# A change to a kernel

A Trainium2 kernel in Tile for eight cores. Each change is traced through the code before it is run; then its result is given, and at the end why.

## The inputs

From the reference program:

~~~python
kernel_name = 'mk_conv_preact_d2_conv_nchw32_r2_8fecf5'
~~~

The reference program's inputs, by name, type and shape, before any split over the cores:

~~~text
x: bfloat16 [8, 32, 192, 192]
L0_conv_w_off: bfloat16 [64, 32, 3, 3]
L0_conv_b_off: bfloat16 [64]
L0_conv_w_dcn: bfloat16 [32, 32, 3, 3]
L0_conv_b_dcn: bfloat16 [32]
L1_conv_w1: bfloat16 [32, 64]
L1_conv_b1: bfloat16 [64]
L1_conv_w2: bfloat16 [64, 288]
L1_conv_b2: bfloat16 [288]
~~~

## The kernel

This version passes the check below. Parts that the changes do not touch are left out, as marked.

~~~python
import contextlib
import ml_dtypes
import numpy as np
from concourse import mybir
import concourse.bass as bass
from concourse.libnrt import PhysicalAddress, get_dma_mask_from_physical, logical_to_physical_core_id
BF = mybir.dt.bfloat16
F32 = mybir.dt.float32
A = mybir.AluOpType
AF = mybir.ActivationFunctionType
AX = mybir.AxisListType
BR = 25
W = 192
WP = 194
SHIFT = 92
CH = [(0, 5)] + [(5 + 4 * i, 4) for i in range(5)]
XG = [(2 * i, 2) for i in range(5)] + [(10, 1), (11, 1), (12, 1)]
ORDER = [5, 0, 1, 2, 3, 4]
SG = [(2 * i, 2) for i in range(10)] + [(20, 1), (21, 2), (23, 2)]
HW = W * W
def input_shard_spec():
    return {"x": (("core_a", "core_b"), None, None, None)}
def _const_tables():
# ... lines 24 to 28 left out
    for rt in range(2):
# ... lines 30 to 40 left out
    for rt in range(2):
# ... lines 42 to 50 left out
    cb = np.concatenate([a.reshape(128, -1) for a in (ie, perm, idn, mk)], axis=1).astype(ml_dtypes.bfloat16)
    cf = np.concatenate([gm, cm], axis=1)
    return cf, cb
def _core_tables():
    t = np.zeros((8, 128, 96), np.float32)
    p = np.arange(128)
    for pid in range(8):
# ... lines 58 to 62 left out
        for pp in range(128):
            rt, par = pp // 64, (pp // 32) % 2
# ... lines 65 to 87 left out
def kernel(tc, ins, outs):
# ... lines 89 to 91 left out
    V, S, G, T = nc.vector, nc.scalar, nc.gpsimd, nc.tensor
    cf_np, cb_np = _const_tables()
    cf_d = nc.inline_tensor(cf_np, name="cf_tab")
    cb_d = nc.inline_tensor(cb_np, name="cb_tab")
    ct_d = nc.inline_tensor(_core_tables(), name="core_tab")
    NCB = cb_np.shape[1]
    land = nc.dram_tensor("land", [8, 32, W, W], BF)
    pid = nc.partition_id()
    R0 = (pid % 2) * SHIFT
    with contextlib.ExitStack() as es:
        const = es.enter_context(tc.tile_pool(name="const", bufs=1))
        big = es.enter_context(tc.tile_pool(name="big", bufs=1))
        big2 = es.enter_context(tc.tile_pool(name="big2", bufs=2))
        small = es.enter_context(tc.tile_pool(name="small", bufs=2))
        psO = es.enter_context(tc.tile_pool(name="psO", bufs=2, space=bass.MemoryType.PSUM))
        psS = es.enter_context(tc.tile_pool(name="psS", bufs=1, space=bass.MemoryType.PSUM))
        psC = es.enter_context(tc.tile_pool(name="psC", bufs=1, space=bass.MemoryType.PSUM))
        setup_cm = tc.tile_pool(name="setup", bufs=1)
# ... lines 110 to 113 left out
        def load_xe(w):
            xe = big2.tile([128, 27, W], BF, name="xe")
            xe_t.append(xe)
            for (lo, hi) in ((-1, 14), (14, 26)):
                for b in range(4):
                    a0, a1 = max(lo, 0 if b == 0 else lo), (min(hi, 25) if b == 3 else hi)
                    nc.sync.dma_start(out=xe[b * 32:(b + 1) * 32, a0 + 1:a1 + 1, :], in_=x[w][:, bass.ds(R0 + 25 * b + a0, a1 - a0), :])
        XC = {}
        for ci, (r0, n) in enumerate(CH):
            for w in range(2):
                if ci == 5 or w == 0:
                    XC[w, ci] = big.tile([128, 4, n, WP], BF, name="xc%d_%d" % (ci, w))
                else:
                    XC[w, ci] = XC[0, ci]
        def load_xw(w, ci):
            r0, n = CH[ci]
            t = XC[w, ci]
            for b in range(4):
                for d in range(3):
                    lo, hi = r0, r0 + n
                    if d == 0 and b == 0 and lo == 0:
                        lo = 1
                    if d == 2 and b == 3 and hi == 25:
                        hi = 24
                    nc.sync.dma_start(out=t[d * 32:(d + 1) * 32, b, lo - r0:hi - r0, 1:193],
# ... lines 139 to 164 stand in the diff
            load_xw(0, ci)
        load_xw(1, 5)
        GM, CM = cf[:, 0:128], cf[:, 128:256]
        o = 0
        IE = cb[:, o:o + 256]; o += 256
        PERM = cb[0:64, o:o + 64]; o += 64
        IDN = cb[:, o:o + 32]; o += 32
        MK = cb[:, o:o + 384]; o += 384
        DXM = big.tile([128, 23, WP], BF, name="DXM")
        DXYM = big.tile([128, 22, WP], BF, name="DXYM")
        DYM = big.tile([128, 22, W], BF, name="DYM")
        D5 = [(big.tile([128, 6, WP], BF, name="DX5_%d" % w), big.tile([128, 5, WP], BF, name="DXY5_%d" % w),
# ... lines 177 to 189 stand in the diff
        M0, M5 = ct[:, 32:33], ct[:, 32 + 24:32 + 25]
# ... lines 191 to 196 stand in the diff
            mine = small.tile([128, 2], F32, name="mine")
            if w == 0:
                act_sums(xe, a, 0, 14, 7)
                act_sums(xe, a, 1, 21, 4)
                NG = 7
                st = small.tile([128, NG, 2, 3], F32, name="st")
                for gi, (r0, n) in enumerate(SG[:NG]):
                    V.bn_stats(st[:, gi, :, :].rearrange("p a b -> p (a b)"), xe[:, r0 + 1:r0 + 1 + n, :].rearrange("p r w -> p (r w)"))
                s1 = small.tile([128, 3, NG * 2], F32, name="s1")
                mk1, mkc = msk["a"][:, 0:NG], msk["ac"][:, 0:NG]
                sv = s1[:].rearrange("p a (g h) -> p a g h", h=2)
                V.tensor_tensor(out=sv[:, 0], in0=st[:, :, :, 1], in1=mkc, op=A.mult)
                V.tensor_tensor(out=sv[:, 1], in0=sv[:, 0], in1=st[:, :, :, 1], op=A.mult)
                V.tensor_tensor(out=sv[:, 2], in0=st[:, :, :, 2], in1=mk1, op=A.mult)
                V.tensor_tensor(out=s1[:, 1, :], in0=s1[:, 1, :], in1=s1[:, 2, :], op=A.add)
                V.tensor_reduce(out=mine[:], in_=s1[:, 0:2, :], axis=AX.X, op=A.add)
                V.tensor_tensor(out=mine[:], in0=mine[:], in1=a[:, :, 0], op=A.add)
                V.scalar_tensor_tensor(out=mine[:], in0=a[:, :, 1], scalar=M5, in1=mine[:], op0=A.mult, op1=A.add)
# ... lines 215 to 224 stand in the diff
            S.copy(xe[96:128, 26, :], xe[96:128, 24, :])
        def exchange(mine, nm):
            every = small.tile([128, 8, 2], F32, name="every" + nm, bufs=1)
            with tc.collective(replica_groups=[list(range(8))], shared_outs=[every[:]], sems=1) as cc:
                cc.remote_dma_broadcast_einops(every[:], mine[:], remote_sem=cc.sems[0], repeat="R p f -> S p R f")
                cc.wait_inc(cc.sems[0], 16, acquire=[every[:]])
            return every
        def total(every):
            tmp = small.tile([128, 8, 2], F32, name="ex_tmp")
            V.tensor_tensor(out=tmp[:], in0=every[:], in1=ct[:, 0:16].rearrange("p (r f) -> p r f", f=2), op=A.mult)
            tot = small.tile([128, 2], F32, name="ex_tot")
            V.tensor_reduce(out=tot[:], in_=tmp[:].rearrange("p r f -> p f r"), axis=AX.X, op=A.add)
            return tot
        I32 = mybir.dt.int32
        def moments(pg, n):
            me = small.tile([128, 2], F32, name="me")
            V.tensor_scalar(out=me[:], in0=pg, scalar1=1.0 / n, scalar2=None, op0=A.mult)
            nm2 = small.tile([128, 1], F32, name="nm2")
            V.scalar_tensor_tensor(out=nm2[:], in0=me[:, 0:1], scalar=me[:, 0:1], in1=me[:, 1:2], op0=A.mult, op1=A.subtract)
            var = small.tile([128, 1], F32, name="var")
            V.tensor_scalar(out=var[:], in0=nm2[:], scalar1=-1.0, scalar2=1e-5, op0=A.mult, op1=A.add)
            rstd = small.tile([128, 1], F32, name="rstd")
            V.tensor_scalar(out=rstd[:].bitcast(I32), in0=var[:].bitcast(I32), scalar1=1, scalar2=None, op0=A.logical_shift_right)
            V.tensor_scalar(out=rstd[:].bitcast(I32), in0=rstd[:].bitcast(I32), scalar1=-1, scalar2=0x5F3759DF, op0=A.mult, op1=A.add)
            nt = small.tile([128, 1], F32, name="nt")
            for _ in range(3):
                V.tensor_scalar(out=nt[:], in0=rstd[:], scalar1=var[:, 0:1], scalar2=rstd[:, 0:1], op0=A.mult, op1=A.mult)
                V.tensor_scalar(out=nt[:], in0=nt[:], scalar1=-0.5, scalar2=1.5, op0=A.mult, op1=A.add)
                V.tensor_scalar(out=rstd[:], in0=rstd[:], scalar1=nt[:, 0:1], scalar2=None, op0=A.mult)
            mb = small.tile([128, 1], BF, name="mb")
            S.copy(mb[:], me[:, 0:1])
            mf = small.tile([128, 1], F32, name="mf")
            S.copy(mf[:], mb[:])
            return me, rstd, mb, mf
        def fill(eng, dst, val, shape):
            p0, p1 = shape[0]
            f = shape[1]
            if f[0] == 2:
# ... lines 263 to 269 stand in the diff
            T.matmul(pg[:, 0, 0:2], lhsT=GM, rhs=tot[:], start=True, stop=True)
            yield
            me, rstd, mb, mf = moments(pg[:, 0, 0:2], 2.0 * HW)
            Wo = small.tile([96, 3, 64], BF, name="Wo")
            V.tensor_scalar(out=Wo[:], in0=Wo0[:], scalar1=rstd[0:96, 0:1], scalar2=None, op0=A.mult)
            Wd = small.tile([128, 2, 3, 64], BF, name="Wd")
            V.tensor_scalar(out=Wd[:], in0=Wd0[:], scalar1=rstd[:, 0:1], scalar2=None, op0=A.mult)
            yield
            pb = psum_small()
            for b in range(4):
                for xy in range(2):
                    for kw in range(3):
                        T.matmul(pb[b * 32:(b + 1) * 32, 0, xy:xy + 1], lhsT=Wo[:, kw, xy * 32:(xy + 1) * 32], rhs=mb[0:96, :], start=kw == 0, stop=kw == 2)
            for rt in range(2):
                for i in range(6):
                    T.matmul(pb[rt * 64:(rt + 1) * 64, 1, 0:1], lhsT=Wd[0:64, i // 3, i % 3, :], rhs=mb[0:64, :], start=i == 0, stop=i == 5)
            yield
            bo = small.tile([128, 2], F32, name="bo")
            V.tensor_tensor(out=bo[:], in0=b12[:, 0:2], in1=pb[:, 0, 0:2], op=A.subtract)
            V.tensor_scalar(out=bo[:], in0=bo[:], scalar1=0.5, scalar2=None, op0=A.mult)
            bd = small.tile([128, 1], F32, name="bd")
            V.tensor_tensor(out=bd[:], in0=b12[:, 2:3], in1=pb[:, 1, 0:1], op=A.subtract)
            NORM[w] = (Wo, Wd, bo, bd, mf)
        def pads_x(w, ci):
# ... lines 294 to 307 stand in the diff
                return dx, dxy, dy, 20, 21
            return DXM, DXYM, DYM, -1, 0
        def diffs(w, ci, E):
            r0, n = CH[ci]
            dx, dxy, dy, bx, by = dtiles(w, ci)
            xe = xe_t[w]
            lo = {0: -1, 5: 20}.get(ci, r0 + 1)
            lo2 = {0: 0, 5: 21}.get(ci, r0 + 1)
            hi = r0 + n + 1
            E.tensor_tensor(out=dx[:, lo - bx:hi - bx, 2:193], in0=xe[:, lo + 1:hi + 1, 0:191], in1=xe[:, lo + 1:hi + 1, 1:192], op=A.subtract)
            E.tensor_scalar(out=dx[:, lo - bx:hi - bx, 1:194:192], in0=dx[:, lo - bx:hi - bx, 2:193:190], scalar1=-1.0, scalar2=None, op0=A.mult)
            E.tensor_tensor(out=dxy[:, lo2 - by:hi - by, 1:194], in0=dx[:, lo2 - 1 - bx:hi - 1 - bx, 1:194], in1=dx[:, lo2 - bx:hi - bx, 1:194], op=A.subtract)
            E.tensor_tensor(out=dy[:, lo2 - by:hi - by, :], in0=xe[:, lo2:hi, :], in1=xe[:, lo2 + 1:hi + 1, :], op=A.subtract)
# ... lines 321 to 327 stand in the diff
                    po = psO.tile([128, 2, 512], F32, name="po")
                    for h0 in range(0, m, 2):
                        hn = min(2, m - h0)
                        for kw in range(3):
                            for b in range(4):
                                T.matmul(po[b * 32:(b + 1) * 32, h0 // 2, 0:hn * W], lhsT=Wo[:, kw, xy * 32:(xy + 1) * 32],
                                         rhs=t[0:96, b, a0 + h0:a0 + h0 + hn, kw:kw + W], start=kw == 0, stop=kw == 2)
                    o0 = a0 * W
                    if m == 1:
                        S.activation(out=th[xy][:, 0, o0:o0 + W], in_=po[:, 0, 0:W], func=AF.Tanh, bias=bo[:, xy:xy + 1], scale=0.5)
                    else:
                        S.activation(out=th[xy][:, 0, o0:o0 + 4 * W].rearrange("p (a b) -> p a b", a=2), in_=po[:, :, 0:2 * W], func=AF.Tanh, bias=bo[:, xy:xy + 1], scale=0.5)
            return th
        def v3(ap):
            return ap.rearrange("p (r w) -> p r w", w=W)
        def sample(w, ci, th):
            r0, n = CH[ci]
            N = n * W
            dx, dxy, dy, bx, by = dtiles(w, ci)
            rx, ry = r0 - bx, r0 - by
            P2, Y2 = th
            for D2 in th:
                V.tensor_scalar(out=D2[:, 1, 0:N], in0=D2[:, 0, 0:N], scalar1=0.5, scalar2=0.0, op0=A.mult, op1=A.min)
                V.tensor_scalar(out=D2[:, 0, 0:N], in0=D2[:, 0, 0:N], scalar1=0.5, scalar2=0.0, op0=A.mult, op1=A.max)
            g = chk.tile([128, 2, 2, 5 * W], BF, name="g", bufs=1)
            for rs in range(2):
                for s in range(2):
                    V.tensor_tensor(out=v3(g[:, rs, s, 0:N]), in0=v3(P2[:, s, 0:N]), in1=dxy[:, ry + rs:ry + rs + n, 1 + s:193 + s], op=A.mult)
            yield
            V.tensor_tensor(out=g[:, :, 0, 0:N], in0=g[:, :, 0, 0:N], in1=g[:, :, 1, 0:N], op=A.add)
            for rs in range(2):
                V.tensor_tensor(out=g[:, rs, 0, 0:N], in0=g[:, rs, 0, 0:N], in1=dy[:, ry + rs:ry + rs + n, :].rearrange("p r w -> p (r w)"), op=A.add)
            a = chk.tile([128, 2, 5 * W], BF, name="a", bufs=1)
            for s in range(2):
                V.tensor_tensor(out=v3(a[:, s, 0:N]), in0=v3(P2[:, s, 0:N]), in1=dx[:, rx:rx + n, 1 + s:193 + s], op=A.mult)
            b = chk.tile([128, 2, 5 * W], BF, name="b", bufs=1)
            V.tensor_tensor(out=b[:, :, 0:N], in0=g[:, :, 0, 0:N], in1=Y2[:, :, 0:N], op=A.mult)
            yield a, b
        def gather(w, ci, a, b):
            xe = xe_t[w]
            r0, n = CH[ci]
            groups = [(r0, 0, 2 * ci + 1)] if ci else [(-1, -1, 0), (1, 1, 1)]
            for (ro, l0, pr) in groups:
# ... lines 371 to 376 left out
                for si, (t, par) in enumerate(seq):
                    for rt in range(2):
                        sl = slice(rt * 64, (rt + 1) * 64)
# ... lines 380 to 388 left out
                else:
                    S.copy(st_t[:, :, pr:pr + 2, 1:193], ps[:, :, 0:2 * W].rearrange("p a (r w) -> p a r w", w=W))
        def halos(w):
            mf = NORM[w][4]
            cp = S.copy
            cp(st_t[32:64, :, 13, 1:193], st_t[64:96, :, 0, 1:193])
            cp(st_t[96:128, 0, 13, 1:193], st_t[0:32, 1, 0, 1:193])
            cp(st_t[0:32, :, 13, 1:193], st_t[96:128, :, 1, 1:193])
            cp(st_t[64:96, 0, 13, 1:193], st_t[32:64, 1, 1, 1:193])
            fill(S, st_t[64:128, 1, 13, :], mf, ((64, 128), (2, WP)))
            cp(st_t[96:128, :, 0, 1:193], st_t[0:32, :, 12, 1:193])
            cp(st_t[32:64, 1, 0, 1:193], st_t[64:96, 0, 12, 1:193])
            fill(S, st_t[32:64, 0, 0, :], mf, ((32, 64), (2, WP)))
        ACC = {}
        def conv2(w, gi):
            Wo, Wd, bo, bd, mf = NORM[w]
            x1 = x1_t[w]
            acc = ACC[w]
            p0, n = XG[gi]
            pc = psC.tile([128, 2, 512], F32, name="psc")
            t = XC[w, min(p0 // 2, 5)]
            q0 = CH[min(p0 // 2, 5)][0]
            for par in ((1, 0) if p0 == 12 else (0,)):
                for k in (1, 0):
                    for rt in range(2):
                        b = 2 * rt + k
                        if p0 < 12:
                            for pr in range(2):
                                sl = 2 * p0 + pr + 1 - q0
                                T.matmul(pc[rt * 64 + pr * 32:rt * 64 + pr * 32 + 32, k, 0:n * W], lhsT=IDN[0:32, :], rhs=t[0:32, b, sl:sl + 2 * n - 1:2, 1:193], start=True, stop=False)
                        else:
                            g = 32 + 32 * par
                            T.matmul(pc[rt * 64 + par * 32:rt * 64 + par * 32 + 32, k, 0:W], lhsT=IDN[g:g + 32, :], rhs=t[g:g + 32, b, 24 - q0, 1:193], start=True, stop=False)
            for d in range(2):
                for kw in range(3):
                    for k in range(2):
                        for rt in range(2):
                            T.matmul(pc[rt * 64:(rt + 1) * 64, k, 0:n * W], lhsT=Wd[k * 64:(k + 1) * 64, d, kw, :],
                                     rhs=st_t[k * 64:(k + 1) * 64, rt, p0 + d:p0 + d + n, kw:kw + W], start=False, stop=d == 1 and kw == 2)
            for ks in ([slice(0, 2)] if 1 <= gi <= 4 else [slice(0, 1), slice(1, 2)]):
                nk, k = ks.stop - ks.start, ks.start
                S.activation(out=x1[:, ks, p0 + 1:p0 + 1 + n, 1:193], in_=pc[:, ks, 0:n * W].rearrange("p k (r w) -> p k r w", w=W), func=AF.Identity, bias=bd[:, 0:1], scale=1.0, accum_out=acc[:, 0, gi, k:k + 1])
# ... lines 431 to 443 stand in the diff
            yield
            tot = total(every)
            pg = psum_small()
            T.matmul(pg[:, 0, 0:2], lhsT=GM, rhs=tot[:], start=True, stop=True)
            T.matmul(pg[:, 0, 2:3], lhsT=CM, rhs=tot[:, 0:1], start=True, stop=True)
            yield
            chm = small.tile([128, 1], F32, name="chm")
            V.tensor_scalar(out=chm[:], in0=pg[:, 0, 2:3], scalar1=1.0 / HW, scalar2=None, op0=A.mult)
            me, rstd, mb, mf = moments(pg[:, 0, 0:2], 2.0 * HW)
            pooled = small.tile([128, 1], F32, name="pooled")
            V.tensor_scalar(out=pooled[:], in0=chm[:], scalar1=me[:, 0:1], scalar2=rstd[:, 0:1], op0=A.subtract, op1=A.mult)
            ph = psum_small()
            T.matmul(ph[0:64, 0, 0:1], lhsT=w1f[:], rhs=pooled[0:32, :], start=True, stop=True)
            fill(S, x1[:, :, :, 0:194:193].rearrange("p a b c -> p (a b) c"), mf, ((0, 128), (3, 28, 2)))
# ... lines 458 to 464 stand in the diff
                T.matmul(pk[:, 0, t:t + 1], lhsT=w2f[:, t, :, :].rearrange("h g c -> h (g c)"), rhs=hdn[:], start=True, stop=True)
            yield
            ks = small.tile([128, 9], F32, name="ks")
            V.tensor_tensor(out=ks[:], in0=pk[:, 0, 0:9], in1=b12[:, 3:12], op=A.add)
            V.tensor_scalar(out=ks[:], in0=ks[:], scalar1=rstd[:, 0:1], scalar2=None, op0=A.mult)
            ksum = small.tile([128, 1], F32, name="ksum")
            V.tensor_reduce(out=ksum[:], in_=ks[:], axis=AX.X, op=A.add)
            bw = small.tile([128, 1], F32, name="bw")
            V.tensor_scalar(out=bw[:], in0=ksum[:], scalar1=mf[:, 0:1], scalar2=-1.0, op0=A.mult, op1=A.mult)
            V.tensor_scalar(out=ks[:, 4:5], in0=ks[:, 4:5], scalar1=1.0, scalar2=None, op0=A.add)
            Ww = small.tile([128, 2, 3, 64], BF, name="Ww")
            MK3 = MK.rearrange("p (h d o) -> p h d o", h=3, d=2)
            tw = small.tile([128, 2, 64], F32, name="tw")
            for kw in range(3):
                V.tensor_scalar(out=tw[:], in0=MK3[:, 0], scalar1=ks[:, kw:kw + 1], scalar2=None, op0=A.mult)
# ... lines 480 to 516 stand in the diff
            r = SHIFT * q + 25 * b + lo
# ... lines 518 to 556 stand in the diff
                ACC[w] = small.tile([128, 2, 8, 2], F32, name="acc")
                G.memset(ACC[w][:], 0.0)
                G.memset(x1_t[w][0:32, :, 0, :], 0.0)
                G.memset(x1_t[w][64:96, :, 0, :], 0.0)
            diffs(0, 5, V)
            b12b = setup.tile([32, 12], F32, name="b12b")
            G.tensor_copy(b12b[:], bb[:])
            G.tensor_copy(b1f[:], b1b[:])
            G.tensor_copy(w1f[:], w1b[:])
            for g in range(4):
                G.tensor_copy(w2f[:, :, g, :], w2b[:].rearrange("h (c t) -> h t c", t=9))
            won = setup.tile([64, 9, 32], BF, name="won")
            S.copy(won[:], wn_o[:].rearrange("o (c t) -> o t c", t=9))
            wdn = setup.tile([32, 9, 4, 32], BF, name="wdn")
            for g in range(4):
                S.copy(wdn[:, :, g, :], wn_d[:].rearrange("o (c t) -> o t c", t=9))
            pw = psO.tile([128, 2, 512], F32, name="po")
            for kh in range(3):
                for kw in range(3):
                    T.matmul(pw[kh * 32:(kh + 1) * 32, 0, kw * 64:(kw + 1) * 64], lhsT=won[:, kh * 3 + kw, :], rhs=PERM, start=True, stop=True)
            S.copy(Wo0[:], pw[0:96, 0, 0:192].rearrange("p (k o) -> p k o", k=3))
            pw2 = psO.tile([128, 2, 512], F32, name="po")
            for t in range(9):
                T.matmul(pw2[:, 0, t * 32:(t + 1) * 32], lhsT=wdn[:, t, :, :].rearrange("o g c -> o (g c)"), rhs=IDN[0:32, :], start=True, stop=True)
            WT = pw2[:, 0, 0:288].rearrange("p (a b o) -> p a b o", a=3, b=3)
            for g in range(4):
                for (pin, d, po, kh) in ((0, 0, 0, 1), (0, 0, 1, 0), (1, 0, 0, 0), (0, 1, 1, 2), (1, 1, 0, 2), (1, 1, 1, 1)):
                    if pin == g % 2:
                        S.copy(Wd0[g * 32:(g + 1) * 32, d, :, po * 32:(po + 1) * 32], WT[g * 32:(g + 1) * 32, kh, :, :])
            pbb = psO.tile([128, 2, 512], F32, name="po")
            T.matmul(pbb[:, 0, 0:12], lhsT=CM[0:32, :], rhs=b12b[:], start=True, stop=True)
            S.copy(b12[:], pbb[:, 0, 0:12])
            setup_cm.__exit__(None, None, None)
            chk = es.enter_context(tc.tile_pool(name="chk", bufs=2))
            diffs(0, 0, G)
            tot = total(every)
# ... lines 593 to 664 stand in the diff
                for _ in g:
# ... lines 666 to 673 stand in the diff
~~~

## The check

Each version is built for the chip and then run in the instruction-level simulator with its race detector on. The run must end, and the outputs must be finite and agree with the reference within bounds. A version can fail by a data race, a semaphore race, a deadlock, NaN or inf, wrong values, a read of memory that it has not written, or a refusal by the build. The simulator fills memory that was never written with NaN and refuses most reads of bytes that still belong to an earlier tile. Tile gives a tile its slot at its first write; tiles of one tag take their slots in the order in which the code first writes them, while other ready work may be reordered; a deadlock over slots is found when the kernel is built. The race detector takes semaphore waits and drains, with what follows from them, as order. Queue order serves between TensorE's matmuls and transposes, except in the row-tile case below; on another engine it does not order a compute instruction's write after an earlier compute instruction's read, whatever the distance. It also counts as data races, when nothing orders them, two engines on one PSUM bank and 32-partition quadrant, reads included; two matmuls from different row tiles of one tiling mode into one bank and quadrant; and two Pool instructions in which different Q7 cores both read or both write the same 16 partitions, the cores being counted from each operand's start partition. A wait on an engine's compute instruction covers its earlier compute instructions. Most reads of SBUF or PSUM bytes last written under another tensor's name are refused, padding included.

## Change 1, to the kernel above

~~~diff
--- before.py
+++ after.py
@@ -139,26 +139,26 @@
                                       in_=x[w][:, bass.ds(R0 + 25 * b + lo + d - 1, hi - lo), :])
         load_xe(0)
         ct = const.tile([128, 96], F32, name="ct")
-        S.dma_start(out=ct[:], in_=ct_d[bass.ds(nc.scalar.partition_id(), 1)].rearrange("a p f -> (a p) f"))
+        nc.sync.dma_start(out=ct[:], in_=ct_d[bass.ds(nc.sync.partition_id(), 1)].rearrange("a p f -> (a p) f"))
         cf = const.tile([128, 256], F32, name="cf")
-        S.dma_start(out=cf[:], in_=cf_d[:, :])
+        nc.sync.dma_start(out=cf[:], in_=cf_d[:, :])
         cb = const.tile([128, NCB], BF, name="cb")
-        S.dma_start(out=cb[:], in_=cb_d[:, :])
+        nc.sync.dma_start(out=cb[:], in_=cb_d[:, :])
         wn_o = setup.tile([64, 288], BF, name="wn_o")
-        S.dma_start(out=wn_o[:], in_=ins["L0_conv_w_off"].rearrange("o c a b -> o (c a b)"))
+        nc.sync.dma_start(out=wn_o[:], in_=ins["L0_conv_w_off"].rearrange("o c a b -> o (c a b)"))
         wn_d = setup.tile([32, 288], BF, name="wn_d")
-        S.dma_start(out=wn_d[:], in_=ins["L0_conv_w_dcn"].rearrange("o c a b -> o (c a b)"))
+        nc.sync.dma_start(out=wn_d[:], in_=ins["L0_conv_w_dcn"].rearrange("o c a b -> o (c a b)"))
         load_xw(0, 5)
         bb = setup.tile([32, 12], BF, name="bb")
-        S.dma_start(out=bb[:, 0:2], in_=ins["L0_conv_b_off"].rearrange("(c t) -> c t", t=2))
-        S.dma_start(out=bb[:, 2:3], in_=ins["L0_conv_b_dcn"].rearrange("(c t) -> c t", t=1))
-        S.dma_start(out=bb[:, 3:12], in_=ins["L1_conv_b2"].rearrange("(c t) -> c t", t=9))
+        nc.sync.dma_start(out=bb[:, 0:2], in_=ins["L0_conv_b_off"].rearrange("(c t) -> c t", t=2))
+        nc.sync.dma_start(out=bb[:, 2:3], in_=ins["L0_conv_b_dcn"].rearrange("(c t) -> c t", t=1))
+        nc.sync.dma_start(out=bb[:, 3:12], in_=ins["L1_conv_b2"].rearrange("(c t) -> c t", t=9))
         w1b = setup.tile([32, 64], BF, name="w1b")
-        S.dma_start(out=w1b[:], in_=ins["L1_conv_w1"][:, :])
+        nc.sync.dma_start(out=w1b[:], in_=ins["L1_conv_w1"][:, :])
         w2b = setup.tile([64, 288], BF, name="w2b")
-        S.dma_start(out=w2b[:], in_=ins["L1_conv_w2"][:, :])
+        nc.sync.dma_start(out=w2b[:], in_=ins["L1_conv_w2"][:, :])
         b1b = setup.tile([64, 1], BF, name="b1b")
-        S.dma_start(out=b1b[:], in_=ins["L1_conv_b1"].rearrange("(p o) -> p o", o=1))
+        nc.sync.dma_start(out=b1b[:], in_=ins["L1_conv_b1"].rearrange("(p o) -> p o", o=1))
         load_xw(0, 0)
         load_xe(1)
         for ci in (1, 2, 3, 4):
@@ -177,13 +177,13 @@
                big.tile([128, 5, W], BF, name="DY5_%d" % w)) for w in range(2)]
         st_t = big.tile([128, 2, 14, WP], BF, name="S")
         x1_t = [big.tile([128, 2, 14, WP], BF, name="x1_%d" % w) for w in range(2)]
-        ot = big.tile([128, 2, 14, W], BF, name="ot")
+        ot = big.tile([128, 2, 2, 8, W], BF, name="ot")
         junk = big.tile([128, 9 * W], BF, name="junk")
         zt = const.tile([128, 200], BF, name="zt")
         b12 = const.tile([128, 12], F32, name="b12")
         b1f = const.tile([64, 1], F32, name="b1f")
         w1f = const.tile([32, 64], F32, name="w1f")
-        w2f = const.tile([64, 9, 4, 32], F32, name="w2f")
+        w2f = const.tile([64, 9, 4, 32], BF, name="w2f")
         Wo0 = const.tile([96, 3, 64], BF, name="Wo0")
         Wd0 = const.tile([128, 2, 3, 64], BF, name="Wd0")
         msk = {"a": ct[:, 32:58].rearrange("p (g h) -> p g h", h=2), "ac": ct[:, 58:84].rearrange("p (g h) -> p g h", h=2)}
@@ -191,6 +191,7 @@
         def act_sums(xe, a, i, r0, n):
             S.activation(out=junk[:, 0:n * W], in_=xe[:, r0 + 1:r0 + 1 + n, :].rearrange("p r w -> p (r w)"), func=AF.Identity, accum_out=a[:, 0, i:i + 1])
             S.activation(out=junk[:, 0:n * W], in_=xe[:, r0 + 1:r0 + 1 + n, :].rearrange("p r w -> p (r w)"), func=AF.Square, accum_out=a[:, 1, i:i + 1])
+        MINE = []
         def stats_first(w):
             xe = xe_t[w]
             a = small.tile([128, 2, 4], F32, name="asum")
@@ -215,10 +216,11 @@
             else:
                 for i, (r0, n) in enumerate(((0, 4), (4, 8), (12, 9), (21, 4))):
                     act_sums(xe, a, i, r0, n)
+                    yield
                 V.tensor_tensor(out=mine[:], in0=a[:, :, 1], in1=a[:, :, 2], op=A.add)
                 V.scalar_tensor_tensor(out=mine[:], in0=a[:, :, 0], scalar=M0, in1=mine[:], op0=A.mult, op1=A.add)
                 V.scalar_tensor_tensor(out=mine[:], in0=a[:, :, 3], scalar=M5, in1=mine[:], op0=A.mult, op1=A.add)
-            return mine
+            MINE.append(mine)
         def edge_rows(w):
             xe = xe_t[w]
             S.copy(xe[0:32, 0, :], xe[0:32, 2, :])
@@ -263,7 +265,10 @@
                 src = zt[p0:p1, 0:f[1]]
             else:
                 src = zt[p0:p1, 0:f[1] * f[2]].rearrange("p (a b) -> p a b", b=f[2])
-            S.activation(out=dst, in_=src, func=AF.Identity, bias=val[p0:p1, 0:1], scale=1.0)
+            if eng is S:
+                S.activation(out=dst, in_=src, func=AF.Identity, bias=val[p0:p1, 0:1], scale=1.0)
+            else:
+                eng.tensor_scalar(out=dst, in0=src, scalar1=val[p0:p1, 0:1], scalar2=None, op0=A.add)
         NORM = {}
         def fold_first(w, tot):
             pg = psum_small()
@@ -294,14 +299,14 @@
             mf = NORM[w][4]
             r0, n = CH[ci]
             t = XC[w, ci]
-            fill(S, t[0:96, :, :, 0:194:193].rearrange("p a b c -> p (a b) c"), mf, ((0, 96), (3, 4 * n, 2)))
+            fill(G, t[0:96, :, :, 0:194:193].rearrange("p a b c -> p (a b) c"), mf, ((0, 96), (3, 4 * n, 2)))
             if ci == 0:
-                fill(S, t[0:32, 0, 0, :], mf, ((0, 32), (2, WP)))
+                fill(G, t[0:32, 0, 0, :], mf, ((0, 32), (2, WP)))
             if ci == 5:
-                fill(S, t[64:96, 3, n - 1, :], mf, ((64, 96), (2, WP)))
+                fill(G, t[64:96, 3, n - 1, :], mf, ((64, 96), (2, WP)))
         def pads_s(w):
             mf = NORM[w][4]
-            fill(S, st_t[:, :, :, 0:194:193].rearrange("p a b c -> p (a b) c"), mf, ((0, 128), (3, 28, 2)))
+            fill(G, st_t[:, :, :, 0:194:193].rearrange("p a b c -> p (a b) c"), mf, ((0, 128), (3, 28, 2)))
         def dtiles(w, ci):
             if ci == 5:
                 dx, dxy, dy = D5[w]
@@ -321,7 +326,7 @@
         def offsets(w, ci):
             Wo, Wd, bo, bd, mf = NORM[w]
             r0, n = CH[ci]
-            th = [chk.tile([128, 2, 5 * W], BF, name="P2"), chk.tile([128, 2, 5 * W], BF, name="Y2")]
+            th = [chk.tile([128, 2, 5 * W], BF, name="P2", bufs=3), chk.tile([128, 2, 5 * W], BF, name="Y2", bufs=3)]
             t = XC[w, ci]
             for xy in range(2):
                 for (a0, m) in ([(0, 4)] if n == 4 else [(0, 1), (1, 4)]):
@@ -431,13 +436,20 @@
                 S.activation(out=junk[:, 0:nk * n * W].rearrange("p (k f) -> p k f", k=nk), in_=pc[:, ks, 0:n * W], func=AF.Square, bias=bd[:, 0:1], scale=1.0, accum_out=acc[:, 1, gi, k:k + 1])
         AFTER = {5: [6], 0: [0, 7], 1: [1], 2: [2], 3: [3], 4: [4, 5]}
         KER = {}
+        CC = []
+        every_b = const.tile([128, 8, 2], F32, name="every_b")
         def dynamic(w):
             x1, acc = x1_t[w], ACC[w]
             m2 = small.tile([128, 2, 16], F32, name="m2")
             V.tensor_tensor(out=m2[:], in0=acc[:].rearrange("p s g k -> p s (g k)"), in1=ct[:, None, 16:32].broadcast_to([128, 2, 16]), op=A.mult)
             mine2 = small.tile([128, 2], F32, name="mine2")
             V.tensor_reduce(out=mine2[:], in_=m2[:], axis=AX.X, op=A.add)
-            every = exchange(mine2, "b%d" % w)
+            if w == 0:
+                every = exchange(mine2, "b0")
+            else:
+                every = every_b
+                CC[0].remote_dma_broadcast_einops(every[:], mine2[:], remote_sem=CC[0].sems[4], repeat="R p f -> S p R f")
+                CC[0].wait_inc(CC[0].sems[4], 16, acquire=[every[:]])
             S.copy(x1[32:64, 1, 0, 1:193], x1[0:32, 0, 13, 1:193])
             S.copy(x1[96:128, 1, 0, 1:193], x1[64:96, 0, 13, 1:193])
             S.copy(x1[96:128, 0, 0, 1:193], x1[0:32, 1, 13, 1:193])
@@ -458,7 +470,7 @@
             fill(S, x1[32:64, 0, 0, :], mf, ((32, 64), (2, WP)))
             fill(S, x1[96:128, 1, 13, :], mf, ((96, 128), (2, WP)))
             yield
-            hdn = small.tile([64, 1], F32, name="hdn")
+            hdn = small.tile([64, 1], BF, name="hdn")
             V.tensor_scalar(out=hdn[:], in0=ph[0:64, 0, 0:1], scalar1=b1f[:, 0:1], scalar2=0.0, op0=A.add, op1=A.max)
             pk = psum_small()
             for t in range(9):
@@ -480,37 +492,36 @@
                 V.scalar_tensor_tensor(out=tw[:], in0=MK3[:, 1], scalar=ks[:, 3 + kw:4 + kw], in1=tw[:], op0=A.mult, op1=A.add)
                 V.scalar_tensor_tensor(out=Ww[:, :, kw, :], in0=MK3[:, 2], scalar=ks[:, 6 + kw:7 + kw], in1=tw[:], op0=A.mult, op1=A.add)
             KER[w] = (Ww, bw)
-        def depthwise(w, i, eng):
+        def depthwise(w, k, i0, eng):
             Ww, bw = KER[w]
             x1 = x1_t[w]
-            pc = psO.tile([128, 2, 512], F32, name="po")
             for po in range(2):
+                pc = psO.tile([128, 2, 512], F32, name="po")
                 for d in range(2):
                     for kw in range(3):
-                        for k in range(2):
-                            for h in range(2):
-                                for rt in range(2):
-                                    c = k * 64 + h * 32
-                                    j = i + 6 * h
-                                    T.matmul(pc[c:c + 32, rt, po * W:(po + 1) * W], lhsT=Ww[rt * 64:(rt + 1) * 64, d, kw, po * 32:(po + 1) * 32],
-                                             rhs=x1[rt * 64:(rt + 1) * 64, k, j + d, kw:kw + W], start=d == 0 and kw == 0, stop=d == 1 and kw == 2)
-            ov = ot[:, :, 2 * i:2 * i + 2, :].rearrange("p a r w -> p a (r w)")
-            if eng is S:
-                S.activation(out=ov, in_=pc[:, :, 0:2 * W], func=AF.Identity, bias=bw[:, 0:1], scale=1.0)
-            else:
-                V.tensor_scalar(out=ov, in0=pc[:, :, 0:2 * W], scalar1=bw[:, 0:1], scalar2=None, op0=A.add)
-        def pieces(q):
+                        for t in range(4):
+                            for rt in range(2):
+                                j = 3 * t + i0 + d
+                                T.matmul(pc[t * 32:(t + 1) * 32, rt, 0:2 * W], lhsT=Ww[rt * 64:(rt + 1) * 64, d, kw, po * 32:(po + 1) * 32],
+                                         rhs=x1[rt * 64:(rt + 1) * 64, k, j:j + 2, kw:kw + W], start=d == 0 and kw == 0, stop=d == 1 and kw == 2)
+                ov = ot[:, k, :, 2 * i0 + po:2 * i0 + po + 3:2, :]
+                iv = pc[:, :, 0:2 * W].rearrange("p a (r w) -> p a r w", w=W)
+                if eng is S or po == 0:
+                    S.activation(out=ov, in_=iv, func=AF.Identity, bias=bw[:, 0:1], scale=1.0)
+                else:
+                    V.tensor_scalar(out=ov, in0=iv, scalar1=bw[:, 0:1], scalar2=None, op0=A.add)
+        def pieces(q, k):
             res = []
             for rt in range(2):
-                for k in range(2):
-                    b = 2 * rt + k
-                    for h in range(2):
-                        lo, hi = (0, 13) if h == 0 else (13, 25)
-                        if q == 0 and b == 3:
-                            hi = min(hi, 21)
-                        if q == 1 and b == 0:
-                            lo = max(lo, 4)
-                        res.append((b, k * 64 + h * 32, rt, lo, hi - lo, lo + 1 - 12 * h))
+                b = 2 * rt + k
+                for t in range(4):
+                    lo, hi = 6 * t, 6 * t + (7 if t == 3 else 6)
+                    if q == 0 and b == 3:
+                        hi = min(hi, 21)
+                    if q == 1 and b == 0:
+                        lo = max(lo, 4)
+                    if lo < hi:
+                        res.append((b, t * 32, rt, lo, hi - lo, lo + 1 - 6 * t))
             return res
         def dst_of(base, img, q, pc):
             b, p0, rt, lo, n, sl = pc
@@ -518,39 +529,45 @@
             return base[img][:, r:r + n, :].rearrange("c r w -> c (r w)")
         def src_of(pc):
             b, p0, rt, lo, n, sl = pc
-            return ot[p0:p0 + 32, rt, sl:sl + n, :].rearrange("p r w -> p (r w)")
-        def ship(w):
-            with tc.collective(replica_groups=[list(range(8))], shared_outs=[land[:]], sems=1, alternate_barrier_sems=True) as cc:
-                for arm in tc.SwitchCoreId([mybir.EngineType.Pool, mybir.EngineType.SP], n=128):
-                    rank = arm.logical % 8
-                    if rank != 0:
-                        dp = logical_to_physical_core_id(arm.logical - rank, arm.node_id_4, trn_type="TRN2")
-                        pa = PhysicalAddress.from_phys(dp, node_id=arm.node_id_4)
-                        mask = get_dma_mask_from_physical(arm.pa.phys, dp)
-                        for pcx in pieces(rank % 2):
-                            cc.remote_dma(dst_of(land, 2 * (rank // 2) + w, rank % 2, pcx), src_of(pcx), remote_sem=cc.sems[0], pid=pa.pnc, routing_id=pa.rid, dma_engine_mask=mask)
-                    else:
-                        cc.wait_entry_barrier(synchronizes=[land[:]])
-                        for pcx in pieces(0):
-                            nc.sync.dma_start(out=dst_of(out, w, 0, pcx), in_=src_of(pcx))
-                yield
-                for arm in tc.SwitchCoreId([mybir.EngineType.Pool, mybir.EngineType.SP], n=128):
-                    rank = arm.logical % 8
-                    if rank == 0:
-                        tot_inc = 0
-                        for r in range(1, 8):
-                            sp = logical_to_physical_core_id(arm.logical + r, arm.node_id_4, trn_type="TRN2")
-                            tot_inc += bin(get_dma_mask_from_physical(sp, arm.pa.phys)).count("1") * len(pieces(r % 2))
-                        cc.wait_inc(cc.sems[0], tot_inc, acquire=[land[:]])
-                        for r in range(1, 8):
-                            im, q = 2 * (r // 2) + w, r % 2
-                            rows = slice(0, 96) if q == 0 else slice(96, 192)
-                            nc.sync.dma_start(out=out[im][:, rows, :], in_=land[im][:, rows, :])
+            return ot[p0:p0 + 32, b % 2, rt, sl:sl + n, :].rearrange("p r w -> p (r w)")
+        def send(w, k):
+            cc = CC[0]
+            for arm in tc.SwitchCoreId([mybir.EngineType.Pool, mybir.EngineType.SP], n=128):
+                rank = arm.logical % 8
+                if rank != 0:
+                    dp = logical_to_physical_core_id(arm.logical - rank, arm.node_id_4, trn_type="TRN2")
+                    pa = PhysicalAddress.from_phys(dp, node_id=arm.node_id_4)
+                    mask = get_dma_mask_from_physical(arm.pa.phys, dp)
+                    for pcx in pieces(rank % 2, k):
+                        cc.remote_dma(dst_of(land, 2 * (rank // 2) + w, rank % 2, pcx), src_of(pcx), remote_sem=cc.sems[2 * w + k], pid=pa.pnc, routing_id=pa.rid, dma_engine_mask=mask)
+                else:
+                    cc.wait_entry_barrier(synchronizes=[land[:]])
+                    for pcx in pieces(0, k):
+                        nc.sync.dma_start(out=dst_of(out, w, 0, pcx), in_=src_of(pcx))
+        def store(w, k):
+            cc = CC[0]
+            for arm in tc.SwitchCoreId([mybir.EngineType.Pool, mybir.EngineType.SP], n=128):
+                rank = arm.logical % 8
+                if rank == 0:
+                    tot_inc = 0
+                    for r in range(1, 8):
+                        sp = logical_to_physical_core_id(arm.logical + r, arm.node_id_4, trn_type="TRN2")
+                        tot_inc += bin(get_dma_mask_from_physical(sp, arm.pa.phys)).count("1") * len(pieces(r % 2, k))
+                    cc.wait_inc(cc.sems[2 * w + k], tot_inc, acquire=[land[:]])
+                    for r in range(1, 8):
+                        im, q = 2 * (r // 2) + w, r % 2
+                        for b in (k, 2 + k):
+                            lo, hi = (4 if q == 1 and b == 0 else 0), (21 if q == 0 and b == 3 else 25)
+                            r0 = SHIFT * q + 25 * b
+                            nc.sync.dma_start(out=out[im][:, r0 + lo:r0 + hi, :], in_=land[im][:, r0 + lo:r0 + hi, :])
         ET = mybir.EngineType
         with tc.manual_schedule(engines={ET.PE, ET.Activation, ET.DVE, ET.Pool}):
             V.memset(zt[:], 0.0)
+            S.activation(out=junk[:, 0:8], in_=zt[:, 0:8], func=AF.Tanh)
             G.memset(Wd0[:], 0.0)
-            mine = stats_first(0)
+            for _ in stats_first(0):
+                pass
+            mine = MINE[0]
             edge_rows(0)
             every = exchange(mine, "a0")
             for w in range(2):
@@ -593,72 +610,95 @@
             for _ in fold_first(0, tot):
                 pass
             pads_x(0, 5)
+            pads_x(0, 0)
             pads_s(0)
             for ci in (1, 2, 3, 4):
                 diffs(0, ci, G)
+                pads_x(0, ci)
             steps = [(w, ci) for w in range(2) for ci in ORDER]
-            ths = {steps[0]: offsets(*steps[0])}
+            ths = {}
+            for st_ in steps[:2]:
+                ths[st_] = offsets(*st_)
             def norm_b():
-                mine = stats_first(1)
-                yield
-                every = exchange(mine, "a1")
-                edge_rows(1)
+                yield from stats_first(1)
+                every = exchange(MINE[1], "a1")
                 diffs(1, 5, G)
                 yield
                 tot = total(every)
-                yield from fold_first(1, tot)
+                for _ in fold_first(1, tot):
+                    pass
+                pads_x(1, 5)
             def tail_a():
-                yield from dynamic(0)
-                yield
-                sh = ship(0)
-                for i in range(7):
-                    depthwise(0, i, S)
-                    if i % 2 == 1:
-                        yield
-                next(sh)
-                yield
-                for _ in sh:
+                d = dynamic(0)
+                next(d)
+                yield
+                next(d)
+                next(d)
+                yield
+                next(d)
+                yield
+                for _ in d:
                     pass
-            side = []
-            NDB = [ci for ci in ORDER[1:]]
+                yield
+                es.enter_context(open_cc())
+                depthwise(0, 0, 0, S)
+                yield
+                depthwise(0, 0, 2, S)
+                send(0, 0)
+                yield
+                depthwise(0, 1, 0, S)
+                yield
+                depthwise(0, 1, 2, S)
+                send(0, 1)
+                yield
+                store(0, 0)
+                store(0, 1)
+            @contextlib.contextmanager
+            def open_cc():
+                with tc.collective(replica_groups=[list(range(8))], shared_outs=[land[:], every_b[:]], sems=5) as cc:
+                    CC.append(cc)
+                    yield
+            side, pend = [], []
+            def slot():
+                for g in list(side):
+                    try:
+                        next(g)
+                        break
+                    except StopIteration:
+                        side.remove(g)
             for i, (w, ci) in enumerate(steps):
                 if i == 1:
                     side.append(norm_b())
+                    edge_rows(1)
                 if i == 6:
                     pads_s(1)
-                def slot():
-                    for g in list(side):
-                        try:
-                            next(g)
-                            break
-                        except StopIteration:
-                            side.remove(g)
                 sm = sample(w, ci, ths[w, ci])
                 next(sm)
                 slot()
-                if i + 1 < len(steps):
-                    nw, nci = steps[i + 1]
-                    pads_x(nw, nci)
+                if i + 2 < len(steps):
+                    nw, nci = steps[i + 2]
                     ths[nw, nci] = offsets(nw, nci)
                 if i >= 1:
                     pw_, pci = steps[i - 1]
                     for gi in AFTER[pci]:
                         conv2(pw_, gi)
                     if pw_ == 0 and pci != 5:
-                        load_xw(1, pci) if pci != 4 else load_xw(1, 4)
+                        load_xw(1, pci)
                 a, b = next(sm)
-                if w == 1 and NDB:
-                    pass
                 gather(w, ci, a, b)
-                if w == 0 and i >= 2 and i <= 5:
+                if 2 <= i <= 6:
                     diffs(1, ORDER[i - 1], G)
-                if w == 1 and i == 6:
-                    diffs(1, 4, G)
+                    if i > 2:
+                        pend.append(ORDER[i - 2])
+                if i == 7:
+                    pend.append(4)
                 if ci == 0:
                     halos(w)
                 if i == 6:
                     side.append(tail_a())
                 slot()
+                while pend and 1 in NORM:
+                    pads_x(1, pend.pop(0))
             for gi in AFTER[steps[-1][1]]:
                 conv2(1, gi)
             for g in side:
@@ -666,8 +706,9 @@
                     pass
             for _ in dynamic(1):
                 pass
-            sh = ship(1)
-            for i in range(7):
-                depthwise(1, i, S if i % 2 == 0 else V)
-            for _ in sh:
-                pass
+            for k in range(2):
+                depthwise(1, k, 0, V)
+                depthwise(1, k, 2, V)
+                send(1, k)
+            for k in range(2):
+                store(1, k)
~~~

### Trace

1. The diff in order.
   - Constant loads move from `S.dma_start` to `nc.sync.dma_start`.
   - `ot` becomes [128,2,2,8,W].
   - `w2f` and `hdn` become BF.
   - `stats_first` becomes a generator filling `MINE`.
   - `fill` gains a non-S branch, `eng.tensor_scalar`, and `pads_x` and `pads_s` pass G.
   - P2 and Y2 get `bufs=3`.
   - The `b1` exchange moves onto `CC[0].sems[4]` with the const tile `every_b`.
   - `depthwise`, `pieces` and `src_of` go to four row groups per k. `ship` becomes `send` and `store` on one collective with five sems.
   - A Tanh warms up on `junk`.
   - The loop issues offsets two steps ahead and the pads early, through `pend`.

2. Types: `T.matmul(pk..., lhsT=w2f..., rhs=hdn[:])` has both operands BF now, and `G.tensor_copy` and `V.tensor_scalar` write them. The Tanh reads `zt` after `V.memset(zt[:], 0.0)`. Both close.

3. Space. P2 and Y2 each hold 2·5·192·2 = 3840 bytes, so the third slots add 7680. `ot` goes from 10752 to 12288, and `w2f` from 4608 to 2304. `every_b` adds 64, so growth is about 6976 bytes. The visible sum is big 131628, big2 20736, const about 7100, chk 38400 and small about 6800, near 204700. The Trainium skill gives about 208 KiB usable, 212992. Roughly 8 KB is left, so nothing printed overflows; lines 371 to 376 are left out.

4. Slots of P2 and Y2. Before the loop, steps 0 and 1 take slots 0 and 1. At i=0 `next(sm)` reads slot 0, then `offsets` of step 2 takes slot 2 before `sample` 0 ends. At i=1 step 3 takes slot 0, whose last reader was issued at i=0. At i=9 step 11 takes slot 2 after step 8. No cycle arises.

5. Is NORM[1] set before `offsets(1,5)` at i=4? `stats_first(1)` yields four times: two slots at i=1 and two at i=2. The first slot of i=3 appends MINE[1], exchanges, runs `diffs(1,5,G)` and yields. The second slot of i=3 folds and runs `pads_x(1,5)`. NORM[1] is therefore ready. `edge_rows(1)` at i=1 precedes every `diffs(1,...)`.

6. Pads of the shared XC tiles. `load_xw(1,0)` comes at i=2, `pads_x(1,0)` at i=3, and `offsets(1,0)` (step 7) at i=5. A middle chunk, ci=2: load at i=4, pad at i=5, offsets at i=7. Last, ci=4: load at i=6, pad at i=7, offsets at i=9. `offsets(0,4)` was issued at i=3, before its tile was repadded. The values hold.

7. `depthwise`: `j = 3 * t + i0 + d` has maximum 9+2+1 = 12, so rows 12 to 13 of 14 are read. Row tile rt writes only bank rt, with 384 floats of 512, and each t owns one quadrant. So no two row tiles meet in a bank, and each start clears only its own bank and quadrant. Output rows are 0,2 and 1,3 for i0=0, and 4,6 and 5,7 for i0=2: eight rows, each written once. `lo + 1 - 6 * t` starts at 1, and t=3 takes 7 rows, 1 to 7, in range.

8. `store` reads block rows lo to hi, 4..25 for q=1,b=0 and 0..21 for q=0,b=3. `pieces` covers the same union. `tot_inc` counts the mask bits times the same `pieces(r % 2, k)`, and each (w,k) has its own semaphore 0 to 3, with 4 for `every_b`. The wait for one k cannot be met by increments of another.

9. `tail_a` takes the yields of `dynamic(0)` as one, two, one, then the rest, so KER[0] exists before `depthwise(0,...)`. Its nine yields fit the eleven slots from i=6 to i=11. CC is filled before `dynamic(1)` uses it. `wait_entry_barrier` now runs four times on one collective; the Trainium skill does not say how the builder treats the repeats, and no printed line fails there.

10. The Pool fills. Operands are `zt` (BF, SBUF), `val` ([P,1] F32, SBUF) and a destination in SBUF, so Pool may touch all of them. For `pads_x(0, 5)`, the first fill writes `t[0:96, :, :, 0:194:193]` for all four b and n=4 rows, including partitions 64:96, b=3, row 3, columns 0 and 193. The next Pool instruction, `fill(G, t[64:96, 3, n - 1, :], mf, ((64, 96), (2, WP)))`, writes columns 0 to 193 of that same row, corners included. The bytes overlap.

11. Which cores write them? Counted from the operand's start, the first fill has start 0, so partitions 64 to 79 belong to core 4 and 80 to 95 to core 5. The second has start 64, so those same groups belong to cores 0 and 1. Different Q7 cores write the same bytes in back-to-back instructions. The Trainium skill states that consecutive Pool instructions are no barrier between the cores, and that a Pool instruction that reads partitions a different core wrote in the one before needs a wait on the first one's completion.

12. Does a line supply that wait? Both fills wait on the same earlier writers, `zt` from V and `mf` from S, which says nothing of the first fill's completion. No DMA or other engine stands between them. The second depends on the first only as a write after a write on the same queue. Whether Tile adds a self-wait for that pair is not shown in the printed lines. On S, where both fills stood before, there were no separate cores to disagree.

13. Do the reads matter as well? The second fill reads `zt[64:96]` and `mf[64:96]` with cores 0 and 1. The following `pads_x(0, 0)` fill reads `zt[0:96]` and `mf[0:96]`, where cores 4 and 5 take those partitions. It targets another tile, so no data dependence joins the two. The check counts reads by different cores too, so this pair is a second place.

14. Other Pool neighbours. `fill(G, t[0:32, 0, 0, :])` starts at 0, so its cores agree with the 0:96 fill. `pads_s` starts at 0. The memset of `x1_t[w][64:96, :, 0, :]` starts at 64, but no other Pool instruction writes its bytes. The shifted ci=5 fill is alone, and it occurs for w=0 and again for w=1.

15. Weighing: slots, values, banks and semaphore counts all close. What stays open is the shifted-start fill beside the 0:96 fill, met at `pads_x(0, 5)`, before the main loop. The forecast is a data race between Q7 cores there, with a pass left if a self-wait lies between them.

Verdict before the run: it fails with a data race (chance of passing: 38 in 100).

### Result

The version passed the check.

## Why change 1 passed

A near version read memory that it had not written, or went out of bounds:

~~~text
concourse.bass_interp.WorkerFailure: Worker process crashed during simulation: 1 (exit code 1), 2 (exit code 1), 3 (exit code 1), 4 (exit code 1), 5 (exit code 1), 6 (exit code 1), 7 (exit code 1), 8 (exit code 1)
Worker 1 raised RuntimeError: Attempt to read data for sbuf tensor xe_187 (id: 23) accessed memory that's partially uninitialized
(The other workers' errors are in this exception's `raised`, and on stderr.)
~~~

From that version to this one:

~~~diff
--- before.py
+++ after.py
@@ -623,5 +623,4 @@
                 yield from stats_first(1)
                 every = exchange(MINE[1], "a1")
-                edge_rows(1)
                 diffs(1, 5, G)
                 yield
@@ -671,4 +670,5 @@
                 if i == 1:
                     side.append(norm_b())
+                    edge_rows(1)
                 if i == 6:
                     pads_s(1)
~~~

The place most easily broken is row 0 of `xe` for image w=1. `load_xe` skips row 0 of partitions 0:32 and row 26 of partitions 96:128. `edge_rows(1)` fills them.

The change puts a `yield` after each of the four `act_sums` in `stats_first(1)`. With two `slot()` calls a step, `exchange(MINE[1], "a1")` is reached only in the first slot of i=3. But `diffs(1, ORDER[i - 1], G)` at i=2 is `diffs(1, 0, G)`: `lo` is -1, so `xe[:, lo + 1:hi + 1, 0:191]` starts at row 0.

Calling `edge_rows(1)` directly under `if i == 1:` issues the copies before that read. The near version kept the call after the exchange, in i=3, and its message says an `xe` tile was "partially uninitialized"; of the reads issued on that tile before i=3, only that `diffs(1, 0, G)` takes row 0, since `act_sums` reads rows 1 to 25. The kernel before the change was safe because its `norm_b` reached `edge_rows(1)` in the second slot of i=1.

The deciding rule comes from the check and the code: for most reads of SBUF or PSUM, the bytes must be written, under the same tile's name, by an instruction issued before the one that reads them.

On a chip. No chip run of this version is shown, and a pass in the simulator leaves that open.

The trace in hindsight. Step 15's forecast and step 13's "second place" went wrong; the overlap in step 10 and the core counts in step 11 are true. Step 12 left open whether a wait joins the two overlapping fills, then step 15 let that decide. They are a write after a write on one tile, a dependence that Tile tracks; the run reported no race there or for the `zt` reads of step 13, though the page does not show the emitted wait.

Step 14 is also false in method: it compared bytes, while the check names partitions. `G.memset(x1_t[w][64:96, :, 0, :], 0.0)` at w=0, then `G.memset(ACC[w][:], 0.0)` at w=1, gives partitions 64 to 95 to cores 0, 1 and then 4, 5, and that pair stands in the earlier passing kernel. It should have lowered the forecast.

Step 9 miscounted: `tail_a` has eight yields, so nine advances. Step 5 is true: `edge_rows(1)` at i=1 precedes every `diffs(1, ...)`, the one at i=2 included, though it does not name row 0 as what rests on that order.

To carry over. When yields are added to a generator whose later lines write what a main loop reads, count the slots until that write and compare with the loop's first read. Before forecasting a Pool core race from a shifted start partition, look for the same pattern in unchanged, passing lines and for a tracked dependence between the two writes.
